# Scale-factor set-up: row sums moved to the scalar engine and cross-partition maxima moved to the tensor engine

A Trainium2 kernel in raw Bass, reviewed for correctness before it was run.

## The reference

~~~python
import numpy as np
import jax
import jax.numpy as jnp
def _softmax(x, axis=-1):
    return jax.nn.softmax(x, axis=axis)
def _gelu(x):
    return jax.nn.gelu(x, approximate=True)
def _silu(x):
    return jax.nn.silu(x)
def _sigmoid(x):
    return jax.nn.sigmoid(x)
def _layernorm(x, axis=-1, eps=1e-05):
    m = jnp.mean(x, axis=axis, keepdims=True)
    v = jnp.var(x, axis=axis, keepdims=True)
    return (x - m) / jnp.sqrt(v + eps)
def _scatter_add(tgt, idx, src, axis=0):
    return tgt.at[idx].add(src)
def _segment_sum(src, seg, n):
    return jax.ops.segment_sum(src, seg, n)
kernel_name = 'mk_seq_postln_d1_jaxref_r4_864b27'
def setup_inputs(seed: int=0):
    np.random.seed(seed)
    _w = jnp.asarray
    def _L0_attn_setup():
        import jax, jax.numpy as jnp
        import numpy as np
        B, L, DM = (4, 512, 256)
        key = jax.random.key(seed)
        ks = jax.random.split(key, 13)
        n = lambda k, shape, s=1.0: jax.random.normal(k, shape, dtype=jnp.float32) * s
        W_SCALE = 0.02
        K_SCALE = 0.02
        return {'u': n(ks[0], (B, L, DM)), 'Wq': n(ks[1], (DM, DM), W_SCALE), 'bq': n(ks[2], (DM,), W_SCALE), 'Wk': n(ks[3], (DM, DM), W_SCALE), 'bk': n(ks[4], (DM,), W_SCALE), 'Wv': n(ks[5], (DM, DM), W_SCALE), 'bv': n(ks[6], (DM,), W_SCALE), 'k_kernel': n(ks[7], (DM, L), K_SCALE), 'k_D': n(ks[8], (DM,)), 'ssm_kernel': n(ks[9], (DM, L), K_SCALE), 'D': n(ks[10], (DM,)), 'Wo': n(ks[11], (DM, DM), W_SCALE), 'bo': n(ks[12], (DM,), W_SCALE)}
    _L0_attn_in = _L0_attn_setup()
    def _L0_ffn_setup():
        import jax, jax.numpy as jnp
        import numpy as np
        import math
        BETA = 0.9
        THRESHOLD = 1.0
        NUM_STEPS = 5
        ALPHA = 2.0
        @jax.custom_vjp
        def spike_fn(u):
            return (u > 0).astype(u.dtype)
        def _spike_fwd(u):
            return (spike_fn(u), u)
        def _spike_bwd(u, g):
            s = jnp.pi / 2.0 * ALPHA * u
            return (g * (ALPHA / 2.0) / (1.0 + s * s),)
        spike_fn.defvjp(_spike_fwd, _spike_bwd)
        key = jax.random.key(seed)
        k1, k2, k3 = jax.random.split(key, 3)
        n_embd = 256
        x = jax.random.normal(k1, (4, 512, n_embd), dtype=jnp.float32)
        W_fc = jax.random.normal(k2, (4 * n_embd, n_embd), dtype=jnp.float32) / math.sqrt(n_embd)
        W_proj = jax.random.normal(k3, (n_embd, 4 * n_embd), dtype=jnp.float32) / math.sqrt(4 * n_embd)
        return {'x': x, 'W_fc': W_fc, 'W_proj': W_proj}
    _L0_ffn_in = _L0_ffn_setup()
    _d = {'L0_attn_u': _L0_attn_in['u'], 'L0_attn_Wq': _L0_attn_in['Wq'], 'L0_attn_bq': _L0_attn_in['bq'], 'L0_attn_Wk': _L0_attn_in['Wk'], 'L0_attn_bk': _L0_attn_in['bk'], 'L0_attn_Wv': _L0_attn_in['Wv'], 'L0_attn_bv': _L0_attn_in['bv'], 'L0_attn_k_kernel': _L0_attn_in['k_kernel'], 'L0_attn_k_D': _L0_attn_in['k_D'], 'L0_attn_ssm_kernel': _L0_attn_in['ssm_kernel'], 'L0_attn_D': _L0_attn_in['D'], 'L0_attn_Wo': _L0_attn_in['Wo'], 'L0_attn_bo': _L0_attn_in['bo'], 'L0_ffn_W_fc': _L0_ffn_in['W_fc'], 'L0_ffn_W_proj': _L0_ffn_in['W_proj']}
    _x0 = _d['L0_attn_u']
    _d['L0_attn_u'] = jax.random.normal(jax.random.fold_in(jax.random.key(seed), 1), (16, 512, 256), dtype=_x0.dtype)
    del _x0
    return _d
def reference(L0_attn_u, L0_attn_Wq, L0_attn_bq, L0_attn_Wk, L0_attn_bk, L0_attn_Wv, L0_attn_bv, L0_attn_k_kernel, L0_attn_k_D, L0_attn_ssm_kernel, L0_attn_D, L0_attn_Wo, L0_attn_bo, L0_ffn_W_fc, L0_ffn_W_proj):
    def _L0_attn_ref(u, Wq, bq, Wk, bk, Wv, bv, k_kernel, k_D, ssm_kernel, D, Wo, bo):
        import jax, jax.numpy as jnp
        import numpy as np
        B, L, DM = (4, 512, 256)
        Lseq = u.shape[1]
        fft_size = 2 * Lseq
        q = jnp.einsum('blh,dh->bdl', u, Wq) + bq[None, :, None]
        k = jnp.einsum('blh,dh->bdl', u, Wk) + bk[None, :, None]
        v = jnp.einsum('blh,dh->bdl', u, Wv) + bv[None, :, None]
        k_kernel_f = jnp.fft.rfft(k_kernel, n=fft_size)
        k_f = jnp.fft.rfft(k, n=fft_size)
        shift_k = jnp.fft.irfft(k_kernel_f[None] * k_f, n=fft_size)[..., :Lseq]
        k = shift_k + k_D[None, :, None] * k
        kv = k * v
        kv_f = jnp.fft.rfft(kv, n=fft_size)
        ssm_kernel_f = jnp.fft.rfft(ssm_kernel, n=fft_size)
        y = jnp.fft.irfft(kv_f * ssm_kernel_f[None], n=fft_size)[..., :Lseq]
        y = y + kv * D[None, :, None]
        y = y * q
        y = jnp.swapaxes(y, 1, 2)
        return jnp.einsum('blh,oh->blo', y, Wo) + bo
    def _L0_ffn_ref(x, W_fc, W_proj):
        import jax, jax.numpy as jnp
        import numpy as np
        import math
        BETA = 0.9
        THRESHOLD = 1.0
        NUM_STEPS = 5
        ALPHA = 2.0
        @jax.custom_vjp
        def spike_fn(u):
            return (u > 0).astype(u.dtype)
        def _spike_fwd(u):
            return (spike_fn(u), u)
        def _spike_bwd(u, g):
            s = jnp.pi / 2.0 * ALPHA * u
            return (g * (ALPHA / 2.0) / (1.0 + s * s),)
        spike_fn.defvjp(_spike_fwd, _spike_bwd)
        h = jnp.square(jax.nn.relu(jnp.einsum('bsd,fd->bsf', x, W_fc)))
        y = jnp.einsum('bsf,df->bsd', h, W_proj)
        def step(mem, _):
            reset = jax.lax.stop_gradient(spike_fn(mem - THRESHOLD))
            mem_new = BETA * mem + y - reset * THRESHOLD
            spk = spike_fn(mem_new - THRESHOLD)
            return (mem_new, spk)
        mem0 = jnp.zeros_like(y)
        _, spks = jax.lax.scan(step, mem0, None, length=NUM_STEPS)
        return jnp.sum(spks, axis=0) / NUM_STEPS
    x = L0_attn_u
    x = _layernorm(x + _L0_attn_ref(x, L0_attn_Wq, L0_attn_bq, L0_attn_Wk, L0_attn_bk, L0_attn_Wv, L0_attn_bv, L0_attn_k_kernel, L0_attn_k_D, L0_attn_ssm_kernel, L0_attn_D, L0_attn_Wo, L0_attn_bo), axis=-1)
    x = _layernorm(x + _L0_ffn_ref(x, L0_ffn_W_fc, L0_ffn_W_proj), axis=-1)
    return x
_drawn_inputs = setup_inputs
def setup_inputs(seed=0):
    import zlib
    import numpy as np
    out = dict(_drawn_inputs(seed))
    spreads = {}
    factors = {'L0_attn_bq': 8.0,
     'L0_attn_bk': 8.0,
     'L0_attn_bv': 8.0,
     'L0_attn_k_kernel': 5.25,
     'L0_attn_k_D': 2.704,
     'L0_attn_ssm_kernel': 5.227}
    for name, (base, spread) in spreads.items():
        noise = np.random.default_rng([zlib.crc32(name.encode()), seed]).standard_normal(out[name].shape)
        drawn = base * np.exp(spread * noise) if base else spread * noise
        out[name] = jnp.asarray(drawn.astype(out[name].dtype))
    for name, factor in factors.items():
        out[name] = (out[name] * factor).astype(out[name].dtype)
    return out
~~~

## The kernel before

This version passed the check below.

Parts that the change does not touch are left out, as marked.

~~~python
from contextlib import ExitStack
import concourse.bass as bass
from concourse import mybir
ALU = mybir.AluOpType
ACT = mybir.ActivationFunctionType
F32 = mybir.dt.float32
F16 = mybir.dt.float16
BF16 = mybir.dt.bfloat16
I32 = mybir.dt.int32
AX = mybir.AxisListType
P = 128
B, L, D, F = 16, 512, 256, 1024
NI = L // P
DT = D // P
FT = F // P
TOK = B * L
COL = NI * B
CH = 32
NC = D // CH
G = 8
GPC = CH // G
NG = D // G
HG = G // 2
HP = P // 2
QP = P // 4
ROWS = P + D * 2 * L
NCOPY = 16
SLICE = G * 2 * L
AHEAD = 8
NKP = 2 * AHEAD
NU = 8
UP = TOK // NU
BOTH = 4
PIECES = 2
EPS = 1e-5
X1S = 2.0 ** 10
cW, cK1, cK2, cF, cP, cH, cLK, cLV, cBK, cBV, cL1 = range(11)
NST = 11
def spike_thresholds():
# ... lines 40 to 60 left out
def build(nc, uT, u, wcat, wk_n, wv_n, bias, bo, k1, k2, kd1, kd2, woT, wfT, wpT, out):
    theta = spike_thresholds()
    STAIRS = 2 * len(theta)
    w16_dram = nc.dram_tensor("w16_dram", [P, NC, 2, DT * 3 * CH], F16, kind="Internal").ap()
    ksplit_dram = nc.dram_tensor("ksplit_dram", [2, D * 2 * L], F16, kind="Internal").ap()
    kpad_dram = nc.dram_tensor("kpad_dram", [2, NCOPY, ROWS], F16, kind="Internal").ap()
    with ExitStack() as ctx:
        def sb(name, shape, dt):
            return ctx.enter_context(nc.sbuf_tensor(name, shape, dt))
        def sem(name):
            return ctx.enter_context(nc.semaphore(name))
        qy = sb("qy", [P, D * COL], F32)
        ident = sb("ident", [P, P], F32)
        ident16 = sb("ident16", [P, P], BF16)
        part_max = sb("part_max", [P, 16], F32)
        all_max = sb("all_max", [P, 16], F32)
        u_maxima = sb("u_maxima", [P, NU + 2], F32)
        u_max = sb("u_max", [P, 1], F32)
        data_max = sb("data_max", [P, 4], F32)
        w_scale = sb("w_scale", [P, 6], F32)
        w_unscale = sb("w_unscale", [P, 6], F32)
        d_scale = sb("d_scale", [P, 3], F32)
        d_unscale = sb("d_unscale", [P, 3], F32)
        relu_scale = sb("relu_scale", [P, 1], F32)
        scratch = sb("scratch", [P, 16], F32)
        read_factor = sb("read_factor", [P, 8], F32)
        stair_at = sb("stair_at", [P, 8], F32)
        cell = sb("cell", [P, 2], F32)
        eps = sb("eps", [P, NI], F32)
        half_neg = sb("half_neg", [P, NI], F32)
        KB = 256
        arena = sb("arena", [P, 628 * KB // 4], F32)
        at = [0]
        def part(kb, dt, pattern=None, **dims):
            a = arena[:, int(at[0]):int(at[0] + kb * KB)]
            at[0] += kb * KB
            if dt != F32:
                a = a.bitcast(dt)
            return a.rearrange(pattern, **dims) if pattern else a
        u16 = part(64, F16, "p (a t n) -> p a t n", a=2, t=DT)
        kbuf = part(8, F32, "p (a b n) -> p a b n", a=GPC, b=GPC)
        vbuf = part(8, F32, "p (a b n) -> p a b n", a=GPC, b=GPC)
        kv = part(2, F32)
        wcur = part(0.75, F16, "p (a t n) -> p a t n", a=2, t=DT)
        wnext = part(0.75, F16, "p (a t n) -> p a t n", a=2, t=DT)
        kv16 = part(4, F16, "p (r a n) -> p r a n", r=2, a=2)
        k16 = part(2, F16, "p (a n) -> p a n", a=2)
        causal = part(0.25, F16)
        zeros = part(0.25, F16)
        bias_b = part(3, F32, "p (c s d) -> p c s d", c=NC, s=3)
        t_at = at[0]
        T = part(8 * 8, F16, "p (k c a n) -> p k c a n", k=8, c=HG, a=2)
        step_st = k16[:, 0, 0:P]
        at[0] = 0
        w16 = part(6, F16, "p (c a x) -> p c a x", c=NC, a=2)
        at[0] = t_at + 4 * 8 * KB
        k_st = part(8, F32, "p (c t n) -> p c t n", c=2, t=DT)
        ksplit = part(8, F16, "p (c t a n) -> p c t a n", c=2, t=DT, a=2)
        w_st = part(6, F32, "p (c x) -> p c x", c=NC)
        wn_st = part(4, F32, "p (c t n) -> p c t n", c=2, t=DT)
        kd_st = part(0.25, F32)[:, 0:2 * DT].rearrange("p (c t) -> p c t", c=2)
        at[0] = 0
        wf16 = part(8, F16, "p (a t n) -> p a t n", a=2, t=DT)
        wp16 = part(8, F16, "p (a t n) -> p a t n", a=2, t=FT)
        at[0] = 20 * KB
        stage_at = at[0]
        wf_st = part(8, F32, "p (t n) -> p t n", t=DT)
        wp_st = part(8, F32, "p (t n) -> p t n", t=FT)
        at[0] = stage_at
        h_square = part(8, F32, "p (r n) -> p r n", r=4)
        h16 = part(16, F16, "p (a f n) -> p a f n", a=2, f=FT)
        yT = part(4, F32, "p (t n) -> p t n", t=DT)
        wo = part(2, F32, "p (t n) -> p t n", t=DT)
        bo_b = part(1, F32)
        sum1 = part(4, F32, "p (i n) -> p i n", i=NI)
        u_bo = part(8, F32, "p (r i n) -> p r i n", r=2, i=NI)
        y_seq = part(8, F32, "p (r i n) -> p r i n", r=2, i=NI)
        x1 = part(8, F32, "p (r i n) -> p r i n", r=2, i=NI)
        x16 = part(8, F16, "p (r a t n) -> p r a t n", r=2, a=2, t=DT)
        relu_h = part(16, F32, "p (r n) -> p r n", r=FT)
        spike_count = part(2, BF16)
        x2 = part(4, F32, "p (i n) -> p i n", i=NI)
# ... lines 143 to 148 left out
        ps = ctx.enter_context(nc.psum_tensor("ps", [P, 8, 512], F32))
        PA = ps[:, 0:4, :]
        PAS = (PA, ps[:, 4:8, :])
        PC1 = ps[:, 4:6, :]
        PC2 = ps[:, 6:8, :]
        PT = ps[:, 0:2, :]
        PW = ps[:, 2:4, :]
        PN = PW.rearrange("p a (i n) -> p (a i) n", n=D)
        PH = ps[:, 4:6, :]
        PD = ps[:, 6:8, :]
        ld_k, ld_w, ld_b, ld_wf, ld_wp, ld_wo = (sem(n) for n in ("ld_k", "ld_w", "ld_b", "ld_wf", "ld_wp", "ld_wo"))
        ld_u = [sem(f"ld_u{n}") for n in range(NU)]
        id_zero, id_done, part_max_done, all_max_done = (
            sem(n) for n in ("id_zero", "id_done", "part_max_done", "all_max_done"))
        u_maxima_done, u_max_done, scales1, scale_u, scales2 = (
            sem(n) for n in ("u_maxima_done", "u_max_done", "scales1", "scale_u", "scales2"))
        part_max2_done, all_max2_done, scales3 = (sem(n) for n in ("part_max2_done", "all_max2_done", "scales3"))
        vlink = sem("vlink")
        w_scaled, w_hi, w_lo, f_hi, f_lo = (sem(n) for n in ("w_scaled", "w_hi", "w_lo", "f_hi", "f_lo"))
        u_hi, u_lo, u_scaled, u_lo_pool = (sem(n) for n in ("u_hi", "u_lo", "u_scaled", "u_lo_pool"))
        kpad_zero, kpad_hi, kpad_lo, kpad_head, ksplit_out, w16_out = (
            sem(n) for n in ("kpad_zero", "kpad_hi", "kpad_lo", "kpad_head", "ksplit_out", "w16_out"))
        kpad_out = [sem(f"kpad_out{n}") for n in range(NKP)]
        t_in = [sem(f"t_in{n}") for n in range(4)]
        t2_in = [sem(f"t2_in{n}") for n in range(4)]
        t2_zero = sem("t2_zero")
        t_zero, c1_masked, c2_masked, c2_copied = (
            sem(n) for n in ("t_zero", "c1_masked", "c2_masked", "c2_copied"))
        c1_copied = [sem(f"c1_copied{n}") for n in range(2)]
        c1_half, c2_half, c2_widened, causal_done = (
            sem(n) for n in ("c1_half", "c2_half", "c2_widened", "causal_done"))
        ld_wcur, ld_wnext, wcur_ready = (sem(n) for n in ("ld_wcur", "ld_wnext", "wcur_ready"))
        proj, proj_read, k_hi, k_lo = (sem(n) for n in ("proj", "proj_read", "k_hi", "k_lo"))
        kv_ready, kv_hi, kv_lo, y_ready = (sem(n) for n in ("kv_ready", "kv_hi", "kv_lo", "y_ready"))
        ld_u_seq = [sem(f"ld_u_seq{n}") for n in range(2)]
        u_bo_ready, y_first_ready, y_seq_ready, y_turned, yT_ready, wo_done = (
            sem(n) for n in ("u_bo_ready", "y_first_ready", "y_seq_ready", "y_turned", "yT_ready", "wo_done"))
        sum1_ready, moments1_ready, root1_ready, shift1_ready, x1_ready = (
            sem(n) for n in ("sum1_ready", "moments1_ready", "root1_ready", "shift1_ready", "x1_ready"))
        sum2_ready, moments2_ready, root2_ready, shift2_ready, out_ready = (
            sem(n) for n in ("sum2_ready", "moments2_ready", "root2_ready", "shift2_ready", "out_ready"))
        moments = [sem(f"moments{n}") for n in range(2)]
        var_eps_ready = [sem(f"var_eps_ready{n}") for n in range(2)]
        x_turned, x_hi, x_lo, up_done, relu_ready = (
            sem(n) for n in ("x_turned", "x_hi", "x_lo", "up_done", "relu_ready"))
        square_ready, h_hi, h_lo, down_done, stair, counts_turned = (
            sem(n) for n in ("square_ready", "h_hi", "h_lo", "down_done", "stair", "counts_turned"))
        stored = [sem(f"stored{n}") for n in range(2)]
        block = ctx.enter_context(nc.Block())
        GC = G * COL
        u_st = qy[:, :].rearrange("p (t n) -> p t n", t=DT)
        y_by_token = qy[:, :].rearrange("p (d i b) -> p i d b", d=D, i=NI)
        POOL_PIECES = (5, 7)
# ... lines 202 to 205 left out
        def group_in(buf, s):
            nth = s % GPC
            return buf[:, :, nth] if s % PAIR < GPC else buf[:, nth]
        def keys_of(s):
            return group_in(kbuf, s).rearrange("p q (m b) -> p q m b", b=4)
# ... lines 211 to 221 left out
        PAIR = 2 * GPC
# ... lines 223 to 230 left out
        def _(sp):
            for c, k in enumerate((k1, k2)):
                sp.dma_start(k_st[:, c], k.rearrange("(t p) n -> p t n", p=P)).then_inc(ld_k, 16)
            sp.dma_start(w_st, wcat).then_inc(ld_w, 16)
            for c, w in enumerate((wk_n, wv_n)):
                sp.dma_start(wn_st[:, c], w.rearrange("(t p) n -> p t n", p=P)).then_inc(ld_w, 16)
            for n in range(NU):
                sp.dma_start(u_st[:, :, n * UP:(n + 1) * UP],
                             uT.rearrange("(t p) n -> p t n", p=P)[:, :, n * UP:(n + 1) * UP]).then_inc(ld_u[n], 16)
            def spread(g):
                at, n = g * SLICE, SLICE // 16
                for conv in range(2):
                    src = ksplit_dram[conv, at:at + SLICE].rearrange("(r n) -> r n", n=n)
                    dst = kpad_dram[conv, :, P + at:P + at + SLICE].rearrange("k (r n) -> r k n", n=n)
                    sp.dma_start(dst, src.unsqueeze(1).to_broadcast([16, NCOPY, n])).then_inc(kpad_out[g % NKP], 16)
            def load_windows(conv, half, g):
                row = HG * 2 * L
# ... lines 248 to 256 left out
                else:
                    for n in range(PIECES):
                        sp.dma_start(windows1_of(g, half)[0:HP, n * c:(n + 1) * c].rearrange("p c a n -> p (c a n)"),
                                     bass.AP(first.tensor, first.offset + n * run,
                                             [[ROWS - HP // NCOPY, NCOPY], [-1, HP // NCOPY], [1, run]])
                                     ).then_inc(t_in[g % 2 * 2 + half], 16)
            def load_w(chunk, dst, done):
                sp.dma_start(dst.rearrange("p a t x -> p (a t x)"),
                             w16_dram[:, chunk:chunk + 1].rearrange("p c a x -> p (c a x)")).then_inc(done, 16)
            sp.wait_ge(w16_out, 16)
            load_w(0, wcur, ld_wcur)
# ... lines 268 to 305 left out
            def load_u(b, r):
                sp.dma_start(u_bo[:, r], u[bass.ds(b * NI, NI)].rearrange("i p n -> p i n")).then_inc(ld_u_seq[r], 16)
            def store(b, r):
                sp.wait_ge(out_ready, b + 1)
                sp.dma_start(out[bass.ds(b * NI, NI)].rearrange("i p n -> p i n"), out_buf[:, r]).then_inc(stored[r], 16)
            def next_u(b, r):
                sp.wait_ge(sum1_ready, b - 1)
# ... lines 313 to 323 left out
            store(B - 3, 1)
            store(B - 2, 0)
            store(B - 1, 1)
            for r in range(2):
                sp.wait_ge(stored[r], 16 * (B // 2))
        @block.scalar
        def _(act):
            for c, d in enumerate((kd1, kd2)):
                act.dma_start(kd_st[:, c], d.rearrange("(t p) -> p t", p=P),
                              allow_slow_non_contiguous=True).then_inc(ld_k, 16)
            act.dma_start(bias_b.rearrange("p c s d -> p (c s d)"), bias.partition_broadcast(P)).then_inc(ld_b, 16)
            def as_pairs(dst, src):
                return dst.bitcast(F32), src.bitcast(F32)
            act.wait_ge(id_done, 2)
            nc.scalar.activation(*as_pairs(causal, step_st), ACT.Copy).then_inc(causal_done, 1)
            act.wait_ge(scales1, 1)
            nc.scalar.activation(w_st, w_st, ACT.Copy, scale=w_scale[:, cW:cW + 1]).then_inc(w_scaled, 1)
            act.wait_ge(w_scaled, 1)
            nc.scalar.activation(w16[:, :, 0], w_st, ACT.Copy).then_inc(w_hi, 1)
            for c in range(2):
                nc.scalar.activation(k_st[:, c], k_st[:, c], ACT.Copy,
                                     scale=w_scale[:, cK1 + c:cK1 + c + 1]).then_inc(w_scaled, 1)
            for c in range(2):
                act.wait_ge(w_scaled, c + 2)
                nc.scalar.activation(ksplit[:, c, :, 0], k_st[:, c], ACT.Copy).then_inc(kpad_hi, 1)
            act.wait_ge(w_lo, 1)
            act.wait_ge(w_hi, 1)
            act.dma_start(w16_dram, w16).then_inc(w16_out, 16)
            act.wait_ge(kpad_lo, 2)
            act.wait_ge(kpad_hi, 2)
            for c in range(2):
                act.dma_start(ksplit_dram[c].rearrange("(t p n) -> p t n", p=P, t=DT),
                              ksplit[:, c].rearrange("p t a n -> p t (a n)")).then_inc(ksplit_out, 16)
            act.wait_ge(scale_u, 1)
            act.wait_ge(w16_out, 16)
            for n in range(NU):
                piece, hi = u_st[:, :, n * UP:(n + 1) * UP], u16[:, 0, :, n * UP:(n + 1) * UP]
                if n in POOL_PIECES:
# ... lines 362 to 398 left out
            def norm(half, i, r):
                src, dst = (sum1, x1[:, r]) if half == 0 else (x2, out_buf[:, r])
                act.wait_ge((shift1_ready, shift2_ready)[half], i + 1)
                for j in range(NI):
                    last = nc.scalar.activation(dst[:, j], src[:, j], ACT.Identity, bias=neg_mean[:, half, j:j + 1],
                                                scale=inv_root[:, half, j:j + 1])
                last.then_inc((x1_ready, out_ready)[half], 1)
# ... lines 406 to 416 left out
            HI_LAG = 3
# ... lines 418 to 456 left out
            norm(1, B - 1, 1)
        @block.gpsimd
        def _(pool):
            nc.gpsimd.memset(ident[:, :], 0.0).then_inc(id_zero, 1)
            nc.gpsimd.memset(zeros, 0.0).then_inc(kpad_zero, 1)
            nc.gpsimd.memset(step_st, 1.0).then_inc(id_zero, 1)
            nc.gpsimd.memset(half_neg[:, :], -0.5).then_inc(id_zero, 1)
            nc.gpsimd.memset(eps[:, :], EPS).then_inc(id_zero, 1)
            pool.wait_ge(id_zero, 4)
            nc.gpsimd.affine_select(out=ident[:, :], in_=ident[:, :], compare_op=ALU.not_equal, fill=1.0,
                                    base=0, pattern=[[-1, P]], channel_multiplier=1).then_inc(id_done, 1)
            nc.gpsimd.affine_select(out=step_st, in_=step_st, compare_op=ALU.is_ge, fill=0.0,
                                    base=0, pattern=[[1, P]], channel_multiplier=-1).then_inc(id_done, 1)
            pool.wait_ge(id_done, 1)
            nc.gpsimd.tensor_copy(ident16[:, :], ident[:, :]).then_inc(id_done, 1)
            pool.wait_ge(part_max_done, 1)
            nc.gpsimd.partition_all_reduce(all_max[:, 0:NST], part_max[:, 0:NST], P, bass.bass_isa.ReduceOp.max
                                           ).then_inc(all_max_done, 1)
            pool.wait_ge(w_hi, 1)
            nc.gpsimd.tensor_tensor(w16[:, :, 1], w_st, w16[:, :, 0], ALU.subtract).then_inc(w_lo, 1)
            for c in range(2):
                pool.wait_ge(kpad_hi, c + 1)
                nc.gpsimd.tensor_tensor(ksplit[:, c, :, 1], k_st[:, c], ksplit[:, c, :, 0], ALU.subtract
                                        ).then_inc(kpad_lo, 1)
            pool.wait_ge(u_maxima_done, 1)
            nc.gpsimd.partition_all_reduce(u_max[:, :], u_maxima[:, NU:NU + 1], P, bass.bass_isa.ReduceOp.max
                                           ).then_inc(u_max_done, 1)
            def k_part(s, g):
                pool.wait_ge(k_hi, g + 1)
                nc.gpsimd.tensor_tensor(by_quarter(k16[:, 1]), keys_of(s), by_quarter(k16[:, 0]),
                                        ALU.subtract).then_inc(k_lo, 1)
            def step(s, base, more):
                pool.wait_ge(kv_hi, base + s + 1)
                nc.gpsimd.tensor_tensor(kv16[:, s % 2, 1], kv, kv16[:, s % 2, 0], ALU.subtract).then_inc(kv_lo, 1)
                if not (isinstance(base, int) and base + s == NG - 1):
                    k_part(s + 1, base + s + 1)
            def split_u(n):
                pool.wait_ge(u_hi, n + 1)
                cols = slice(n * UP, (n + 1) * UP)
                nc.gpsimd.tensor_tensor(u16[:, 1, :, cols], u_st[:, :, cols], u16[:, 0, :, cols], ALU.subtract
                                        ).then_inc(u_lo_pool, 1)
            for n in POOL_PIECES:
                split_u(n)
            k_part(0, 0)
            phase1(pool, step)
            pool.wait_ge(part_max2_done, 1)
            nc.gpsimd.partition_all_reduce(all_max[:, cF:cF + 3], part_max[:, cF:cF + 3], P, bass.bass_isa.ReduceOp.max
                                           ).then_inc(all_max2_done, 1)
            def gather(i, r):
                if not isinstance(i, int) or i >= 2:
                    pool.wait_ge(y_turned, i - 1)
                nc.gpsimd.tensor_copy(y_seq[:, r], y_by_token[:, :, :, bass.ds(i, 1)].rearrange("p i d b -> p i (d b)")
                                      ).then_inc(y_seq_ready, 1)
            def add_bo(i, r, nth):
                pool.wait_ge(ld_u_seq[r], 16 * nth)
                nc.gpsimd.tensor_tensor(u_bo[:, r], u_bo[:, r],
                                        bo_b[:, 0:D].unsqueeze(1).to_broadcast([P, NI, D]), ALU.add
                                        ).then_inc(u_bo_ready, 1)
            def h_part(i, f):
                pool.wait_ge(h_hi, i * FT + f + 1)
                nc.gpsimd.tensor_tensor(h16[:, 1, f], h_square[:, f % 4], h16[:, 0, f], ALU.subtract).then_inc(h_lo, 1)
            def root(half, i):
                pool.wait_ge((moments1_ready, moments2_ready)[half], i + 1)
                nc.gpsimd.tensor_tensor(var_eps[:, half], mean_var[:, half, :, 1], eps[:, :], ALU.add
                                        ).then_inc(var_eps_ready[half], 1)
                pool.wait_ge(var_eps_ready[half], i + 1)
                nc.gpsimd.tensor_tensor(inv_root[:, half], var_eps[:, half], half_neg[:, :], ALU.pow
                                        ).then_inc((root1_ready, root2_ready)[half], 1)
            pool.wait_ge(ld_wo, 32)
            add_bo(0, 0, 1)
            add_bo(1, 1, 1)
            pool.wait_ge(y_ready, NG)
            gather(1, 1)
            gather(2, 0)
            root(0, 0)
            def body(i, r, nth, left, first=False):
                if left:
                    root(0, i + 1)
# ... lines 535 to 538 left out
                if left > 1:
                    add_bo(i + 2, r, nth)
                if left > 2:
                    gather(i + 3, 1 - r)
            body(0, 0, 2, 3, True)
            with pool.Fori(0, B // 2 - 2) as pair:
                body(pair * 2 + 1, 1, pair + 2, 3)
                body(pair * 2 + 2, 0, pair + 3, 3)
# ... lines 547 to 549 left out
            root(1, B - 1)
        @block.tensor
        def _(pe):
            def project(quarter, n, banks=PA, before=0):
                if not isinstance(n, int) or n > before:
                    pe.wait_ge(proj_read, n - before)
                for b in range(4 * quarter, 4 * quarter + 4):
                    for i in range(NI):
                        o = banks[:, i, b % 4 * P:b % 4 * P + 3 * CH]
                        tok = b * L + i * P
                        k = 0
                        for t in range(DT):
                            for x, w in ((0, 0), (0, 1), (1, 0)):
                                last = nc.tensor.matmul(o, u16[:, x, t, tok:tok + P],
                                                        wcur[:, w, t],
                                                        start=(k == 0), stop=(k == 3 * DT - 1))
                                k += 1
                last.then_inc(proj, 1)
            def convolve(half, out, data, taps, done):
                for c in range(HG):
                    ch = half * HG + c
                    k = 0
                    for delta in range(NI):
                        cols = (NI - delta) * B
                        for tp, xp in ((0, 0), (0, 1), (1, 0)):
                            last = nc.tensor.matmul(out[:, ch * COL + delta * B:(ch + 1) * COL],
                                                    taps(c, tp)[:, delta * P:(delta + 1) * P],
                                                    data[:, xp, ch * COL:ch * COL + cols],
                                                    start=(k == 0), stop=(k == 3 * NI - 1))
                            k += 1
                last.then_inc(done, 1)
            pe.wait_ge(ld_wcur, 16)
            for quarter in range(GPC):
                pieces = (quarter + 1) * NU // GPC
                by_pool = sum(n < pieces for n in POOL_PIECES)
                pe.wait_ge(u_lo, pieces - by_pool)
                if by_pool:
                    pe.wait_ge(u_lo_pool, by_pool)
                project(quarter, quarter, PAS[quarter % 2], 1)
            def conv1(s, g):
                pe.wait_ge(k_lo, g + 1)
                if not isinstance(g, int) or g >= 2:
                    pe.wait_ge(kv_ready, g - 1)
                for half in range(2):
                    pe.wait_ge(c1_copied[half], g + 1)
                    convolve(half, PC1[:, s % 2], k16, lambda c, a: windows1_of(s, half)[:, c, a], c1_half)
            def conv2(s, g):
# ... lines 597 to 603 left out
            def step(g):
# ... lines 605 to 611 left out
                if g:
                    conv2(g - 1, g - 1)
            def pair_of_steps(nth):
                g = FIRST + 2 * nth
                with pe.If(nth < (NG - GPC - FIRST) // 2):
                    with pe.If(nth % 2 == 0):
                        pe.wait_ge(wcur_ready, nth + FIRST // 2 + 2)
                        project(0, g + GPC)
                    with pe.Else():
                        project(2, g + GPC)
                conv1(0, g)
                conv2(1, g - 1)
                with pe.If(nth < (NG - GPC - FIRST) // 2):
                    with pe.If(nth % 2 == 0):
                        project(1, g + 1 + GPC)
                    with pe.Else():
# ... lines 628 to 630 left out
            FIRST = GPC
            for g in range(FIRST):
                step(g)
            with pe.Fori(0, (NG - FIRST) // 2) as nth:
                pair_of_steps(nth)
            conv2(NG - 1, NG - 1)
            def turn(src, done):
                for i in range(NI):
                    for t in range(DT):
                        last = nc.tensor.transpose(PT[:, t, i * P:(i + 1) * P], src[:, i, t * P:(t + 1) * P],
                                                   ident[:, :])
                last.then_inc(done, 1)
            def turn_y(i, r):
                if isinstance(i, int) and i == 0:
# ... lines 645 to 703 left out
            def turn_counts(i, left):
# ... lines 705 to 707 left out
                for j in range(NI):
                    for t in range(DT):
                        last = nc.tensor.matmul(PN[:, j, t * P:(t + 1) * P], spike_count[:, t * L + j * P:t * L + (j + 1) * P],
                                                ident16[:, :], start=True, stop=True)
                last.then_inc(counts_turned, 1)
            def body(i, r, left):
# ... lines 714 to 725 left out
                down_second(1)
            pe.wait_ge(id_done, 3)
            turn_y(0, 0)
            pe.wait_ge(ld_wo, 32)
# ... lines 730 to 744 left out
        def _(dve):
            links = [0]
            def link(ins):
                links[0] += 1
                ins.then_inc(vlink, 1)
                dve.wait_ge(vlink, links[0])
            def pow2(dst, inv, src, tmp):
                link(nc.vector.tensor_scalar(tmp, src, 1e-12, None, ALU.max))
                link(nc.vector.tensor_scalar(tmp.bitcast(I32), tmp.bitcast(I32), 0x7F800000, None, ALU.bitwise_and))
                link(nc.vector.tensor_scalar(dst.bitcast(I32), tmp.bitcast(I32), -1.0, float(268 << 23),
                                             ALU.mult, ALU.add))
                link(nc.vector.tensor_scalar(inv.bitcast(I32), dst.bitcast(I32), -1.0, float(254 << 23),
                                             ALU.mult, ALU.add))
            nc.vector.memset(T[HP:P, 0:4].rearrange("p k c a n -> p (k c a) n")[:, :, 0:HP], 0.0).then_inc(t_zero, 1)
            link(nc.vector.memset(part_max[:, :], 0.0))
            dve.wait_ge(ld_k, 64)
            for c in range(2):
                tap0 = k_st[:, c, :, 0:1].rearrange("p t o -> p (t o)")
                link(nc.vector.tensor_tensor(tap0, tap0, kd_st[:, c], ALU.add))
            def max_abs(dst, src, axis=AX.XY):
                link(nc.vector.tensor_reduce(dst, src, axis, ALU.max, apply_absolute_value=True))
            def max_of_row_sums(col, src, n):
                link(nc.vector.tensor_reduce(scratch[:, 0:n], src, AX.X, ALU.add, apply_absolute_value=True))
                max_abs(part_max[:, col:col + 1], scratch[:, 0:n], AX.X)
            for c in range(2):
                max_abs(part_max[:, cK1 + c:cK1 + c + 1], k_st[:, c])
            max_of_row_sums(cL1, k_st[:, 0], DT)
            dve.wait_ge(ld_w, 48)
            max_abs(part_max[:, cW:cW + 1], w_st)
            max_of_row_sums(cLK, wn_st[:, 0], DT)
            max_of_row_sums(cLV, wn_st[:, 1], DT)
            dve.wait_ge(ld_b, 16)
            for col, s in ((cBK, 0), (cBV, 1)):
                max_abs(part_max[:, col:col + 1], bias_b[:, :, s])
            dve.wait_ge(vlink, links[0])
            nc.vector.tensor_copy(part_max[:, NST:NST + 1], part_max[:, 0:1]).then_inc(part_max_done, 1)
            dve.wait_ge(all_max_done, 1)
            pow2(w_scale[:, 0:3], w_unscale[:, 0:3], all_max[:, 0:3], scratch[:, 0:3])
            nc.vector.memset(part_max[:, cF:cF + 3], 0.0).then_inc(scales1, 1)
            for n in range(NU):
                dve.wait_ge(ld_u[n], 16)
                max_abs(u_maxima[:, n:n + 1], u_st[:, :, n * UP:(n + 1) * UP])
            nc.vector.tensor_reduce(u_maxima[:, NU:NU + 1], u_maxima[:, 0:NU], AX.X, ALU.max).then_inc(u_maxima_done, 1)
            dve.wait_ge(u_max_done, 1)
            pow2(d_scale[:, 0:1], d_unscale[:, 0:1], u_max[:, :], scratch[:, 0:1])
            nc.vector.memset(cell[:, 0:1], 0.0).then_inc(scale_u, 1)
            link(nc.vector.tensor_scalar(scratch[:, 0:1], u_max[:, :], all_max[:, cLV:cLV + 1], all_max[:, cBV:cBV + 1],
                                         ALU.mult, ALU.add))
            link(nc.vector.tensor_scalar(data_max[:, 1:2], u_max[:, :], all_max[:, cLK:cLK + 1], all_max[:, cBK:cBK + 1],
                                         ALU.mult, ALU.add))
            link(nc.vector.tensor_scalar(data_max[:, 2:3], data_max[:, 1:2], all_max[:, cL1:cL1 + 1], scratch[:, 0:1],
                                         ALU.mult, ALU.mult))
            pow2(d_scale[:, 1:3], d_unscale[:, 1:3], data_max[:, 1:3], scratch[:, 1:3])
            uw = read_factor[:, 1:2]
            link(nc.vector.tensor_tensor(uw, d_unscale[:, 0:1], w_unscale[:, cW:cW + 1], ALU.mult))
            nc.vector.tensor_tensor(read_factor[:, 0:1], uw, d_scale[:, 1:2], ALU.mult)
            link(nc.vector.tensor_scalar(scratch[:, 0:1], d_scale[:, 2:3], d_unscale[:, 1:2], w_unscale[:, cK1:cK1 + 1], ALU.mult, ALU.mult))
            link(nc.vector.tensor_tensor(read_factor[:, 2:3], scratch[:, 0:1], uw, ALU.mult))
            nc.vector.tensor_scalar(read_factor[:, 3:4], d_unscale[:, 2:3], w_unscale[:, cK2:cK2 + 1], uw, ALU.mult, ALU.mult)
            nc.vector.tensor_scalar(bias_b[:, :, 1], bias_b[:, :, 1], scratch[:, 0:1], None, ALU.mult)
            nc.vector.tensor_scalar(bias_b[:, :, 2], bias_b[:, :, 2], d_scale[:, 0:1], w_scale[:, cW:cW + 1],
                                    ALU.mult, ALU.mult)
# ... lines 807 to 816 left out
            def bias_of(chunk, s):
                b = bias_b[:, bass.ds(chunk, 1), s].rearrange("p c d -> p (c d)")
                return b.to_broadcast([P, CH, NI * 4])
            def read_scaled(s, buf, quarter, r, chunk, banks):
                src, factor, bias_s = tiles_of(banks, s), read_factor[:, 2 * s:2 * s + 1], bias_of(chunk, s)
                if r == 0:
                    return nc.vector.scalar_tensor_tensor(buf[:, quarter].rearrange("p b (d m) -> p (b d) m", d=G),
                                                          src, factor, bias_s, ALU.mult, ALU.add)
                for n in range(GPC):
                    some = slice(n * G, (n + 1) * G)
                    last = nc.vector.scalar_tensor_tensor(buf[:, n, quarter].rearrange("p (d m) -> p d m", d=G),
                                                          src[:, some], factor, bias_s[:, some], ALU.mult, ALU.add)
                return last
            def read_keys_queries(quarter, r, n, chunk, banks=PA):
                dve.wait_ge(proj, n + 1)
                read_scaled(0, kbuf, quarter, r, chunk, banks)
                dst = quarter_of(qy[:, bass.ds(chunk * CH * COL, CH * COL)], quarter)
                nc.vector.tensor_tensor(dst.rearrange("p (d i) b -> p d i b", i=NI),
                                        tiles_of(banks, 2).rearrange("p d (i b) -> p d i b", b=4),
                                        bias_of(chunk, 2).rearrange("p d (i b) -> p d i b", b=4), ALU.add)
            def read_values(quarter, r, chunk, banks=PA):
                read_scaled(1, vbuf, quarter, r, chunk, banks).then_inc(proj_read, 1)
# ... lines 839 to 887 left out
            windows1(1, 1)
            dve.wait_ge(u_lo, NU - len(POOL_PIECES))
            dve.wait_ge(u_lo_pool, len(POOL_PIECES))
            dve.wait_ge(w16_out, 16)
# ... lines 892 to 949 left out
            nc.vector.scalar_tensor_tensor(wf16[:, 1], wf_st, w_scale[:, cF:cF + 1], wf16[:, 0],
                                           ALU.mult, ALU.subtract).then_inc(f_lo, 1)
            def norm_factors(half, i, src):
                dve.wait_ge((sum1_ready, sum2_ready)[half], i + 1)
                for j in range(NI):
# ... lines 955 to 965 left out
            def first_sum(i, r):
# ... lines 967 to 970 left out
                nc.vector.tensor_tensor(sum1.rearrange("p i n -> p (i n)"), PW.rearrange("p a n -> p (a n)"),
                                        u_bo[:, r].rearrange("p i n -> p (i n)"), ALU.add).then_inc(sum1_ready, 1)
                norm_factors(0, i, sum1)
            def split_x(i, r):
# ... lines 975 to 982 left out
            def spikes(i, half, edges):
                dve.wait_ge(down_done, i * 2 + half + 1)
                y, c = PD[:, half], spike_count[:, half * 512:(half + 1) * 512]
                for n in edges:
                    if n == 0:
                        ins = nc.vector.tensor_scalar(c, y, stair_at[:, 0:1], None, ALU.is_gt)
                    else:
                        dve.wait_ge(stair, i * STAIRS + half * len(theta) + n)
                        ins = nc.vector.scalar_tensor_tensor(c, y, stair_at[:, n:n + 1], c, ALU.is_gt, ALU.add)
                    ins.then_inc(stair, 1)
            def second_sum(i, r, first):
                dve.wait_ge(counts_turned, i + 1)
# ... lines 995 to 1030 left out
def kernel(**inputs):
# ... lines 1032 to 1047 left out
    for name, a in arrays.items():
        ins[f"in_{name}"] = np.ascontiguousarray(a)
        args.append(nc.dram_tensor(f"in_{name}", a.shape, mybir.dt.from_np(a.dtype), kind="ExternalInput").ap())
    args.append(nc.dram_tensor("out", (B * NI, P, D), F32, kind="ExternalOutput").ap())
# ... lines 1052 to 1055 left out
~~~

## The change

The set-up phase needs maxima over all partitions before it can choose its power-of-two scales. The change replaces the first two `partition_all_reduce` calls on the GpSimd engine with a pair of tensor-engine transposes around a vector-engine max, using PSUM banks that are idle at that point. It also moves the absolute row sums of the taps and of the two weight matrices to the scalar engine through `accum_out`, so that they run beside the vector engine's other reductions. The new temporaries `spread_max` and `row_junk` sit in arena space that `u16` claims only later.

~~~diff
--- before.py
+++ after.py
@@ -75,8 +75,9 @@
         part_max = sb("part_max", [P, 16], F32)
         all_max = sb("all_max", [P, 16], F32)
         u_maxima = sb("u_maxima", [P, NU + 2], F32)
         u_max = sb("u_max", [P, 1], F32)
+        row_sums = sb("row_sums", [P, 6], F32)
         data_max = sb("data_max", [P, 4], F32)
         w_scale = sb("w_scale", [P, 6], F32)
         w_unscale = sb("w_unscale", [P, 6], F32)
         d_scale = sb("d_scale", [P, 3], F32)
@@ -121,10 +122,14 @@
         kd_st = part(0.25, F32)[:, 0:2 * DT].rearrange("p (c t) -> p c t", c=2)
         at[0] = 0
         wf16 = part(8, F16, "p (a t n) -> p a t n", a=2, t=DT)
         wp16 = part(8, F16, "p (a t n) -> p a t n", a=2, t=FT)
+        spread_max = part(0.5, F32)
         at[0] = 20 * KB
         stage_at = at[0]
+        at[0] = 32 * KB
+        row_junk = part(2, F32)
+        at[0] = stage_at
         wf_st = part(8, F32, "p (t n) -> p t n", t=DT)
         wp_st = part(8, F32, "p (t n) -> p t n", t=FT)
         at[0] = stage_at
         h_square = part(8, F32, "p (r n) -> p r n", r=4)
@@ -163,8 +168,10 @@
         u_maxima_done, u_max_done, scales1, scale_u, scales2 = (
             sem(n) for n in ("u_maxima_done", "u_max_done", "scales1", "scale_u", "scales2"))
         part_max2_done, all_max2_done, scales3 = (sem(n) for n in ("part_max2_done", "all_max2_done", "scales3"))
         vlink = sem("vlink")
+        taps_ready, row_sums_done = (sem(n) for n in ("taps_ready", "row_sums_done"))
+        turned0, spread0, max_read = (sem(n) for n in ("turned0", "spread0", "max_read"))
         w_scaled, w_hi, w_lo, f_hi, f_lo = (sem(n) for n in ("w_scaled", "w_hi", "w_lo", "f_hi", "f_lo"))
         u_hi, u_lo, u_scaled, u_lo_pool = (sem(n) for n in ("u_hi", "u_lo", "u_scaled", "u_lo_pool"))
         kpad_zero, kpad_hi, kpad_lo, kpad_head, ksplit_out, w16_out = (
             sem(n) for n in ("kpad_zero", "kpad_hi", "kpad_lo", "kpad_head", "ksplit_out", "w16_out"))
@@ -335,8 +342,16 @@
             def as_pairs(dst, src):
                 return dst.bitcast(F32), src.bitcast(F32)
             act.wait_ge(id_done, 2)
             nc.scalar.activation(*as_pairs(causal, step_st), ACT.Copy).then_inc(causal_done, 1)
+            def add_rows(src, size, n):
+                nc.scalar.activation(row_junk[:, 0:size], src, ACT.Abs, accum_out=row_sums[:, n:n + 1]).then_inc(row_sums_done, 1)
+            act.wait_ge(ld_w, 48)
+            for n in range(2 * DT):
+                add_rows(wn_st[:, n // DT, n % DT], D, DT + n)
+            act.wait_ge(taps_ready, 1)
+            for n in range(DT):
+                add_rows(k_st[:, 0, n], L, n)
             act.wait_ge(scales1, 1)
             nc.scalar.activation(w_st, w_st, ACT.Copy, scale=w_scale[:, cW:cW + 1]).then_inc(w_scaled, 1)
             act.wait_ge(w_scaled, 1)
             nc.scalar.activation(w16[:, :, 0], w_st, ACT.Copy).then_inc(w_hi, 1)
@@ -468,20 +483,14 @@
             nc.gpsimd.affine_select(out=step_st, in_=step_st, compare_op=ALU.is_ge, fill=0.0,
                                     base=0, pattern=[[1, P]], channel_multiplier=-1).then_inc(id_done, 1)
             pool.wait_ge(id_done, 1)
             nc.gpsimd.tensor_copy(ident16[:, :], ident[:, :]).then_inc(id_done, 1)
-            pool.wait_ge(part_max_done, 1)
-            nc.gpsimd.partition_all_reduce(all_max[:, 0:NST], part_max[:, 0:NST], P, bass.bass_isa.ReduceOp.max
-                                           ).then_inc(all_max_done, 1)
             pool.wait_ge(w_hi, 1)
             nc.gpsimd.tensor_tensor(w16[:, :, 1], w_st, w16[:, :, 0], ALU.subtract).then_inc(w_lo, 1)
             for c in range(2):
                 pool.wait_ge(kpad_hi, c + 1)
                 nc.gpsimd.tensor_tensor(ksplit[:, c, :, 1], k_st[:, c], ksplit[:, c, :, 0], ALU.subtract
                                         ).then_inc(kpad_lo, 1)
-            pool.wait_ge(u_maxima_done, 1)
-            nc.gpsimd.partition_all_reduce(u_max[:, :], u_maxima[:, NU:NU + 1], P, bass.bass_isa.ReduceOp.max
-                                           ).then_inc(u_max_done, 1)
             def k_part(s, g):
                 pool.wait_ge(k_hi, g + 1)
                 nc.gpsimd.tensor_tensor(by_quarter(k16[:, 1]), keys_of(s), by_quarter(k16[:, 0]),
                                         ALU.subtract).then_inc(k_lo, 1)
@@ -577,8 +586,18 @@
                                                     data[:, xp, ch * COL:ch * COL + cols],
                                                     start=(k == 0), stop=(k == 3 * NI - 1))
                             k += 1
                 last.then_inc(done, 1)
+            def cross_max(src, n, nth, ready, done):
+                pe.wait_ge(ready, 1)
+                nc.tensor.transpose(ps[0:n, 6, 0:P], src, ident[:, :]).then_inc(turned0, 1)
+                pe.wait_ge(spread0, nth + 1)
+                nc.tensor.transpose(ps[:, 7, 0:n], spread_max[0:n, :], ident[0:n, 0:n]).then_inc(done, 1)
+            pe.wait_ge(id_done, 3)
+            cross_max(part_max[:, 0:NST], NST, 0, part_max_done, all_max_done)
+            pe.wait_ge(max_read, 1)
+            cross_max(u_maxima[:, NU:NU + 1], 1, 1, u_maxima_done, u_max_done)
+            pe.wait_ge(max_read, 2)
             pe.wait_ge(ld_wcur, 16)
             for quarter in range(GPC):
                 pieces = (quarter + 1) * NU // GPC
                 by_pool = sum(n < pieces for n in POOL_PIECES)
@@ -759,34 +778,43 @@
             link(nc.vector.memset(part_max[:, :], 0.0))
             dve.wait_ge(ld_k, 64)
             for c in range(2):
                 tap0 = k_st[:, c, :, 0:1].rearrange("p t o -> p (t o)")
-                link(nc.vector.tensor_tensor(tap0, tap0, kd_st[:, c], ALU.add))
+                ins = nc.vector.tensor_tensor(tap0, tap0, kd_st[:, c], ALU.add)
+                link(ins)
             def max_abs(dst, src, axis=AX.XY):
                 link(nc.vector.tensor_reduce(dst, src, axis, ALU.max, apply_absolute_value=True))
             def max_of_row_sums(col, src, n):
                 link(nc.vector.tensor_reduce(scratch[:, 0:n], src, AX.X, ALU.add, apply_absolute_value=True))
                 max_abs(part_max[:, col:col + 1], scratch[:, 0:n], AX.X)
+            nc.vector.memset(cell[:, 0:1], 0.0).then_inc(taps_ready, 1)
             for c in range(2):
                 max_abs(part_max[:, cK1 + c:cK1 + c + 1], k_st[:, c])
-            max_of_row_sums(cL1, k_st[:, 0], DT)
             dve.wait_ge(ld_w, 48)
             max_abs(part_max[:, cW:cW + 1], w_st)
-            max_of_row_sums(cLK, wn_st[:, 0], DT)
-            max_of_row_sums(cLV, wn_st[:, 1], DT)
+            dve.wait_ge(row_sums_done, 3 * DT)
+            for n, col in enumerate((cL1, cLK, cLV)):
+                max_abs(part_max[:, col:col + 1], row_sums[:, n * DT:(n + 1) * DT], AX.X)
             dve.wait_ge(ld_b, 16)
             for col, s in ((cBK, 0), (cBV, 1)):
                 max_abs(part_max[:, col:col + 1], bias_b[:, :, s])
             dve.wait_ge(vlink, links[0])
             nc.vector.tensor_copy(part_max[:, NST:NST + 1], part_max[:, 0:1]).then_inc(part_max_done, 1)
-            dve.wait_ge(all_max_done, 1)
+            def cross_max(n, nth, dst, done):
+                dve.wait_ge(turned0, nth + 1)
+                link(nc.vector.tensor_reduce(scratch[0:n, 8:9], ps[0:n, 6, 0:P], AX.X, ALU.max))
+                nc.vector.tensor_copy(spread_max[0:n, :], scratch[0:n, 8:9].to_broadcast([n, P])).then_inc(spread0, 1)
+                dve.wait_ge(done, 1)
+                nc.vector.tensor_copy(dst, ps[:, 7, 0:n]).then_inc(max_read, 1)
+                dve.wait_ge(max_read, nth + 1)
+            cross_max(NST, 0, all_max[:, 0:NST], all_max_done)
             pow2(w_scale[:, 0:3], w_unscale[:, 0:3], all_max[:, 0:3], scratch[:, 0:3])
             nc.vector.memset(part_max[:, cF:cF + 3], 0.0).then_inc(scales1, 1)
             for n in range(NU):
                 dve.wait_ge(ld_u[n], 16)
                 max_abs(u_maxima[:, n:n + 1], u_st[:, :, n * UP:(n + 1) * UP])
             nc.vector.tensor_reduce(u_maxima[:, NU:NU + 1], u_maxima[:, 0:NU], AX.X, ALU.max).then_inc(u_maxima_done, 1)
-            dve.wait_ge(u_max_done, 1)
+            cross_max(1, 1, u_max[:, :], u_max_done)
             pow2(d_scale[:, 0:1], d_unscale[:, 0:1], u_max[:, :], scratch[:, 0:1])
             nc.vector.memset(cell[:, 0:1], 0.0).then_inc(scale_u, 1)
             link(nc.vector.tensor_scalar(scratch[:, 0:1], u_max[:, :], all_max[:, cLV:cLV + 1], all_max[:, cBV:cBV + 1],
                                          ALU.mult, ALU.add))
~~~

## The check

The check is the build for the chip, then a run in the instruction-level simulator with its race detector on. The run must end, and the outputs must be finite and agree with the reference within bounds. The ways it can end:

A. it passes
B. a data race: two accesses to the same memory (SBUF, PSUM or DRAM) that nothing orders, a PSUM bank conflict among them
C. a semaphore race: a wait that different increments can meet, or an increment or clear that is not ordered with a wait and can change what the wait sees
D. deadlock or hang: instructions wait on each other for ever, whether the build finds the cycle, the simulator stops, or the run times out
E. NaN or inf turns up in an output or on the way
F. wrong values: finite, but they differ from the reference by more than the check allows
G. a read of memory that was never written or still holds another tile's data, or an access out of bounds
H. the build refuses the kernel: no space, an operand or instruction that the hardware rules do not allow, or a check of the builder such as low-precision accumulation
I. the chip stops the program with an error

## The review, before the run

**Arena overlaps.** These are the riskiest part.

`spread_max` occupies KiB 16 to 16.5, which is `u16[:, 0, 1, 0:256]`, the high half of piece 0. The split into `u16` starts behind `act.wait_ge(scale_u, 1)`. DVE raises `scale_u` only after the second `cross_max`, which waits for `u_max_done`, the completion of PE's last read of `spread_max`. The overlap is ordered.

`row_junk` occupies KiB 32 to 34, the low half of piece 0. ACT's six writes finish before DVE passes `row_sums_done` at 6, and every write of `u16` follows that. `w16` takes KiB 0 to 6 and touches neither. `at[0] = stage_at` puts `wf_st` and `wp_st` back at 20 and 28, as before.

**Repeated writes of `row_junk`.** Six ACT instructions overwrite it with no wait between them, and nothing reads it. Elsewhere the kernel signals only the last of several instructions on one engine, for example `last.then_inc((x1_ready, out_ready)[half], 1)`. It therefore already relies on in-order completion, so this write-after-write is ordered too.

**Row sums.**
- `wn_st[:, n // DT, n % DT]` is [128, 256] and `k_st[:, 0, n]` is [128, 512]; `row_junk` holds 512 floats.
- Columns 0–1 hold the taps, 2–3 the K weights and 4–5 the V weights. This matches `enumerate((cL1, cLK, cLV))`.
- There are 4 + 2 = 6 increments against a wait of `3 * DT` = 6.
- `taps_ready` comes from a memset after both linked `tap0` adds, so ACT sees the updated taps. ACT waits for `ld_w` at 48, the full count of three DMAs.
- ACT rescales `k_st` and `w_st` in place only after `scales1`, which follows all DVE reads and the row sums.
- The second memset of `cell[:, 0:1]` follows the first through ACT and `row_sums_done`.
- `accum_out` must overwrite its column, because `row_sums` has no memset. That is the ordinary meaning of this output.

**The exchange between PE and DVE.**
- PE waits `id_done` 3 and `part_max_done`, writes bank 6 and raises `turned0` to 1.
- DVE reduces bank 6 under `link`, fills `spread_max` and raises `spread0` to 1.
- PE writes bank 7 and raises `all_max_done`. DVE copies bank 7, raises `max_read` to 1 and waits for it before `pow2` reads `all_max`.
- The second round uses 2, 2, `u_max_done` and 2.

Each counter has one incrementing engine. PE never writes bank 6 while DVE reads it, because `spread0` and `max_read` stand between. The first `project` into `ps[:, 4:8, :]` follows `pe.wait_ge(max_read, 2)`, so banks 6 and 7 are free by then.

**Deadlock.** The chain is loads and Pool's identity, then DVE taps, ACT sums, DVE `part_max_done`, PE/DVE round 0, `scales1`, the `u` maxima and round 1. No earlier link waits on a later one. Pool loses two waits, but its next work is gated by `w_hi`, `kpad_hi` and `u_hi`, which follow `scales1` or `scale_u`. PE's wait for `ld_wcur` comes after both rounds, and neither round depends on it.

**Shapes and initialised data.** [128, 11] turns into [11, 128] with the full identity. [11, 128] turns back to [128, 11] with `ident[0:n, 0:n]`. The case n = 1 also works, and the fp32 output avoids the pairing rule that the Trainium skill's PSUM page gives for narrow transposes. `part_max` is zeroed in full, so columns `cF` to `cH` are defined. Only the written rows of `spread_max` are read. `scratch` column 8 exists and its read follows a link.

**Numerics.** Every partition receives the same maximum. A different summation order can move a bound only by rounding, and `pow2` keeps just the exponent.

**Resources.** `row_sums` adds 24 bytes per partition and there are five new semaphores, about 128 named in the visible code. `qy` takes 64 KiB, the arena 157 KiB and the visible small tensors under 2 KiB, which stays inside 224 KiB.

The least trusted place is the `add_rows` helper: the unsynchronised junk output, `accum_out` and the default bias of `ACT.Abs`.

Chances: A 83%, B 5%, C 1%, D 2%, E 1%, F 2%, G 2%, H 3%, I 1%.

Forecast: A.

## The result

The version failed with a data race.

~~~text
RaceCondition: Single-core race (core 0)
WRITE(arena) without proper synchronization with prior op WRITE(arena) which is Activation instruction #5, but this WRITE is only synchronized with Activation instructions through #0.
Prior Instruction I-569 : ACT Activation wait:S[ld_w]>=48 out=[dt.float32@arena_set+8192:[[40192, 128], [1, 256]], dt.float32@row_sums_set+2:[[6, 128], [1, 1]]] in=[dt.float32@arena_set+37632:[[40192, 128], [1, 256]], 0, 1, 0] func=ActivationFunctionType.Abs  update:S[row_sums_done]++1
Current Instruction I-570 : ACT Activation out=[dt.float32@arena_set+8192:[[40192, 128], [1, 256]], dt.float32@row_sums_set+3:[[6, 128], [1, 1]]] in=[dt.float32@arena_set+37888:[[40192, 128], [1, 256]], 0, 1, 0] func=ActivationFunctionType.Abs  update:S[row_sums_done]++1
Prior Instruction Traceback:
  File 
~~~

## The repair

A later version passed the same check. Against the failing version:

~~~diff
--- before.py
+++ after.py
@@ -121,19 +121,19 @@
         wn_st = part(4, F32, "p (c t n) -> p c t n", c=2, t=DT)
         kd_st = part(0.25, F32)[:, 0:2 * DT].rearrange("p (c t) -> p c t", c=2)
         at[0] = 0
         wf16 = part(8, F16, "p (a t n) -> p a t n", a=2, t=DT)
         wp16 = part(8, F16, "p (a t n) -> p a t n", a=2, t=FT)
         spread_max = part(0.5, F32)
         at[0] = 20 * KB
         stage_at = at[0]
         at[0] = 32 * KB
-        row_junk = part(2, F32)
+        row_junk = part(12, F32, "p (n k) -> p n k", n=6)
         at[0] = stage_at
         wf_st = part(8, F32, "p (t n) -> p t n", t=DT)
         wp_st = part(8, F32, "p (t n) -> p t n", t=FT)
         at[0] = stage_at
         h_square = part(8, F32, "p (r n) -> p r n", r=4)
         h16 = part(16, F16, "p (a f n) -> p a f n", a=2, f=FT)
         yT = part(4, F32, "p (t n) -> p t n", t=DT)
         wo = part(2, F32, "p (t n) -> p t n", t=DT)
         bo_b = part(1, F32)
@@ -338,19 +338,19 @@
             for c, d in enumerate((kd1, kd2)):
                 act.dma_start(kd_st[:, c], d.rearrange("(t p) -> p t", p=P),
                               allow_slow_non_contiguous=True).then_inc(ld_k, 16)
             act.dma_start(bias_b.rearrange("p c s d -> p (c s d)"), bias.partition_broadcast(P)).then_inc(ld_b, 16)
             def as_pairs(dst, src):
                 return dst.bitcast(F32), src.bitcast(F32)
             act.wait_ge(id_done, 2)
             nc.scalar.activation(*as_pairs(causal, step_st), ACT.Copy).then_inc(causal_done, 1)
             def add_rows(src, size, n):
-                nc.scalar.activation(row_junk[:, 0:size], src, ACT.Abs, accum_out=row_sums[:, n:n + 1]).then_inc(row_sums_done, 1)
+                nc.scalar.activation(row_junk[:, n, 0:size], src, ACT.Abs, accum_out=row_sums[:, n:n + 1]).then_inc(row_sums_done, 1)
             act.wait_ge(ld_w, 48)
             for n in range(2 * DT):
                 add_rows(wn_st[:, n // DT, n % DT], D, DT + n)
             act.wait_ge(taps_ready, 1)
             for n in range(DT):
                 add_rows(k_st[:, 0, n], L, n)
             act.wait_ge(scales1, 1)
             nc.scalar.activation(w_st, w_st, ACT.Copy, scale=w_scale[:, cW:cW + 1]).then_inc(w_scaled, 1)
             act.wait_ge(w_scaled, 1)
~~~

## Which parts matter

Each of these was run through the same check:

- only the part of the repair at lines 130 to 130 (from `row_junk = part(2, F32)`) of the failing version: was refused by the build ("IndexError: slice (Some(0), Some(256), None) for dimension 1 is out of range [0, 6] for [128, 6, 512] /   line 1080, in kernel: build(nc, *args) /   line 336, in build: @block.scalar")
- only the part of the repair at lines 347 to 347 (from `nc.scalar.activation(row_junk[:, 0:size], src, ACT.Abs, accum_out=row_`) of the failing version: was refused by the build ("IndexError: too many indices for AP: access pattern is 2-dimensional, but 3 were indexed /   line 1080, in kernel: build(nc, *args) /   line 336, in build: @block.scalar")

## Why

**The fault.** `add_rows` sends the elementwise output of every call to the same place: `nc.scalar.activation(row_junk[:, 0:size], src, ACT.Abs, accum_out=row_sums[:, n:n + 1]).then_inc(row_sums_done, 1)`. ACT calls it `2 * DT` = 4 times with `size` 256, then `DT` = 2 times with `size` 512. Nothing on ACT waits for `row_sums_done`; only DVE does, with `dve.wait_ge(row_sums_done, 3 * DT)`.

The waits that the change adds on ACT are `act.wait_ge(ld_w, 48)`, which is raised by DMAs, and `act.wait_ge(taps_ready, 1)`, which is raised by a DVE memset. Neither tells ACT that its own previous activation has finished writing. Six writes to overlapping bytes are therefore unordered by any semaphore.

**The message.** `row_junk` starts at 32 KiB, and 32 × 256 = 8192 floats. Both reported instructions write `arena_set+8192` with `[1, 256]`.

Their accumulator outputs are `row_sums_set+2` and `row_sums_set+3`, which is `DT + n` for n = 0 and n = 1. Their inputs are 37632 and 37888, one `D` = 256 apart, and 37632 / 256 = 147 KiB is where `wn_st` starts. These are the first two trips of the weight loop, so the first repeated write is already refused.

The prior instruction is Activation instruction #5, while the current one is synchronised with Activation instructions only through #0. Here the checker did not take ACT's program order as ordering two overlapping writes.

**The repair.** It has two lines that form one change. `row_junk = part(12, F32, "p (n k) -> p n k", n=6)` makes six slots of 512 floats. `row_junk[:, n, 0:size]` gives each call its own slot, because n runs over 2 to 5 for the weights and 0 to 1 for the taps. No two of the six writes share a byte, so no wait between them is needed.

Neither line stands alone. Each by itself was refused by the build with an IndexError: the new buffer with the old index puts the slice 0:256 on the dimension of size 6, which is out of range, and the new index on the old buffer has too many indices. The runs of parts therefore show that the two belong together, and do not rank them.

This cures the conflict by removing the overlap; it does not hide it. The larger buffer is still safe. It covers KiB 32 to 44, inside the low half of `u16`, which is pieces 0 to 5 of `t` = 0 at 2 KiB each. Splitting into `u16` starts behind `scale_u`. DVE raises that after `row_sums_done` has reached 6, so every junk write has finished by then. Piece 5 belongs to Pool through `POOL_PIECES` and follows `u_hi`.

**What has nothing to do with it.** The repair leaves the tensor-engine transposes, `spread_max`, both `cross_max` helpers, the semaphores `turned0`, `spread0` and `max_read`, the `taps_ready` memset and the use of `accum_out` as they were. The repaired version passed with them.

**Not settled.** Keeping one 2 KiB buffer and waiting on `row_sums_done` before each later call should also order the writes, at the cost of serialising the six activations; not run. The numbering behind #0 and #5 is not explained by the message, and the traceback is cut.

## On a chip

Probably no harm: no instruction reads `row_junk` before `u16` overwrites it, and the sums go to six different columns of `row_sums`, so the order in which the junk writes land cannot change a result. The later reuse as `u16` follows all six completions, since the Trainium skill's PSUM page says that an increment attached to an engine instruction fires when it completes. This rests on the code and that page; no chip run is shown.

## The review in hindsight

The review found the exact place, and even named "the unsynchronised junk output" as least trusted, but closed it with a precedent that does not fit: "It therefore already relies on in-order completion, so this write-after-write is ordered too."

The precedent is `last.then_inc((x1_ready, out_ready)[half], 1)` in `norm`. There each activation writes a different `dst[:, j]`, so no bytes are written twice. It shows that a signal on the last of several instructions covers the earlier ones. It says nothing about overlapping writes with no wait between them.

The visible code pointed the other way. DVE wraps `link(nc.vector.memset(part_max[:, :], 0.0))` in a wait before rewriting columns of `part_max`. Pool has `pool.wait_ge(id_zero, 4)` before it rewrites `ident`, and `spikes` waits on `stair` before each update of `c`, though those two also read what they rewrite.

The review applied that rule itself to `cell[:, 0:1]`, asking what ordered the second memset after the first. The same question put to `row_junk` finds no wait on ACT's own progress. That nothing reads the buffer makes the race harmless to the values but does not remove it.

The rest held: the place of `spread_max`, the count of six increments, the exchange between PE and DVE and the behaviour of `accum_out` all survived unchanged in the version that passed.

## What to carry to other kernels

A discarded output is still a write. When an instruction is wanted only for its accumulator, check where its main output goes, and give each call its own bytes (the repair that passed) or a wait on the previous call (not run). A precedent for one signal after several instructions with disjoint outputs says nothing about overlapping ones; look for one with overlapping bytes on the same engine before relying on engine order. The Trainium skill's page "VectorE: DVE Perf Modes" likewise warns that two consecutive instructions on one engine are not made safe by the pipeline, there for a read after a write.
